# A change to a kernel

A Trainium2 kernel in raw Bass. Each change is traced through the code before it is run; then its result is given, and at the end why.

## The inputs

From the reference program:

~~~python
kernel_name = 'mk_adj_resnorm_d1_adj_r2_edb933'
_drawn_inputs = setup_inputs
def setup_inputs(seed: int=0):
    np.random.seed(seed)
    _w = jnp.asarray
    def _rec_inputs():
        import jax
        import jax.numpy as jnp
        _gk = jax.random.key(seed)
        x = 7.22e-05 + 1 * jax.random.normal(jax.random.fold_in(_gk, 1), (32, 256, 512), jnp.float32)
        _w = (1.0 + jnp.arange(256, dtype=jnp.float32)) ** (-0.5)
        _w = _w / _w.mean()
        _pij = jnp.clip(0.015625 * _w[:, None] * _w[None, :], 0.0, 1.0)
        _a = jax.random.uniform(jax.random.fold_in(_gk, 2), (256, 256)) < _pij
        _a = jnp.logical_or(_a, jnp.eye(256, dtype=bool))
        _af = _a.astype(jnp.float32)
        adj = _af
        return (x, adj)
    x, adj = _rec_inputs()
    def _L0_gnn_setup():
        import jax, jax.numpy as jnp
        import numpy as np
        EPS = 1e-08
        def _row_stochastic_causal(A, causal_mask):
            A = A * causal_mask
            deg = jnp.maximum(A.sum(axis=-1, keepdims=True), EPS)
            return A / deg
        key = jax.random.key(seed)
        k = jax.random.split(key, 5)
        B, N, D = (4, 1024, 512)
        s = 1.0 / np.sqrt(D)
        h = jax.random.normal(k[0], (B, N, D), dtype=jnp.float32)
        W_lang = jax.random.normal(k[1], (D, D), dtype=jnp.float32) * s
        W_grav = jax.random.normal(k[2], (D, D), dtype=jnp.float32) * s
        W_V = jax.random.normal(k[3], (D, D), dtype=jnp.float32) * s
        W_O = jax.random.normal(k[4], (D, D), dtype=jnp.float32) * s
        causal_mask = jnp.tril(jnp.ones((N, N), dtype=jnp.float32))
        gate_logit = jnp.zeros((), jnp.float32)
        log_sigma = jnp.zeros((), jnp.float32)
        return {'h': h, 'causal_mask': causal_mask, 'W_lang': W_lang, 'W_grav': W_grav, 'W_V': W_V, 'W_O': W_O, 'gate_logit': gate_logit, 'log_sigma': log_sigma}
    _L0_gnn_all = _L0_gnn_setup()
    _L0_gnn_in = {k: v for k, v in _L0_gnn_all.items() if k in ('W_lang', 'W_grav', 'W_V', 'W_O', 'gate_logit', 'log_sigma')}
    del _L0_gnn_all
    return {'x': x, 'adj': adj, 'L0_gnn_W_lang': _L0_gnn_in['W_lang'], 'L0_gnn_W_grav': _L0_gnn_in['W_grav'], 'L0_gnn_W_V': _L0_gnn_in['W_V'], 'L0_gnn_W_O': _L0_gnn_in['W_O'], 'L0_gnn_gate_logit': _L0_gnn_in['gate_logit'], 'L0_gnn_log_sigma': _L0_gnn_in['log_sigma']}
def setup_inputs(seed=0):
    import zlib
    import numpy as np
    out = dict(_drawn_inputs(seed))
    spreads = {}
    factors = {}
    for name, (base, spread) in spreads.items():
        noise = np.random.default_rng([zlib.crc32(name.encode()), seed]).standard_normal(out[name].shape)
        drawn = base * np.exp(spread * noise) if base else spread * noise
        out[name] = jnp.asarray(drawn.astype(out[name].dtype))
    for name, factor in factors.items():
        out[name] = (out[name] * factor).astype(out[name].dtype)
    return out
~~~

## The kernel

This version passes the check below.

~~~python
from contextlib import ExitStack
import concourse.bass as bass
from concourse import mybir
F32 = mybir.dt.float32
F32R = mybir.dt.float32r
ALU = mybir.AluOpType
ACT = mybir.ActivationFunctionType
EPS = 1e-8
LN_EPS = 1e-5
P = 128
L, G = 0, 1
def gnn_resnorm(nc, x, adj, w_lang, w_grav, w_v, w_o, gate_logit, log_sigma, out):
    B, N, D = x.shape
    NT, DT = N // P, D // P
    assert N == 256 and D == 512 and B % 4 == 0
    PAIRS = B // 2
    WIDE = 2 * N
    BLK = 32
    x_v = x.rearrange("b (t p) d -> b p t d", p=P)
    out_v = out.rearrange("b (t p) d -> b p t d", p=P)
    def upto(pair, per_pair, k):
        return pair * per_pair + k
    with ExitStack() as ctx:
        def sb(name, shape, dt=F32):
            return ctx.enter_context(nc.sbuf_tensor(name, shape, dt))
        def sem(name):
            return ctx.enter_context(nc.semaphore(name))
        x_nat = sb("x_nat", [P, 2, NT, D])
        x_blk = sb("x_blk", [P, 2, N // BLK, P])
        hT_raw = sb("hT_raw", [P, DT, N])
        hT_hi = [sb(f"hT_hi{i}", [P, DT, 2, N], F32R) for i in range(2)]
        hT_lo = [sb(f"hT_lo{i}", [P, DT, 2, N], F32R) for i in range(2)]
        p_hi = sb("p_hi", [P, 2, DT, 2, N], F32R)
        p_lo = sb("p_lo", [P, 2, DT, 2, N], F32R)
        v_hi = sb("v_hi", [P, 2, NT, D], F32R)
        v_lo = sb("v_lo", [P, 2, NT, D], F32R)
        m_hi = sb("m_hi", [P, 2, DT, D], F32R)
        m_lo = sb("m_lo", [P, 2, DT, D], F32R)
        md_hi = sb("md_hi", [P, 2, DT, P], F32R)
        wvo_hi = sb("wvo_hi", [P, DT, D], F32R)
        wvo_lo = sb("wvo_lo", [P, DT, D], F32R)
        xs = sb("xs", [P, 2, NT, 2, N])
        work = sb("work", [P, 2, 6, WIDE])
        kt_hi = sb("kt_hi", [P, NT, N], F32R)
        kt_lo = sb("kt_lo", [P, NT, N], F32R)
        y = sb("y", [P, 2, NT, D])
        adj_off = sb("adj_off", [P, NT, N])
        ident = sb("ident", [P, P])
        ones = sb("ones", [P, P])
        junk_d = sb("junk_d", [P, 2, NT, P])
        junk_a = sb("junk_a", [P, NT, D])
        r_wide = sb("r_wide", [P, 2, NT, P])
        x_diag = sb("x_diag", [P, 2, 2, NT])
        norm2 = sb("norm2", [P, 2, NT])
        norm = sb("norm", [P, 2, NT])
        rnorm = sb("rnorm", [P, 2, NT])
        floor = sb("floor", [P, 2, 2, NT])
        sums = sb("sums", [P, 2, 2, NT])
        den = sb("den", [P, 2, 2, NT])
        rden = sb("rden", [P, 2, 2, NT])
        coef = sb("coef", [P, 2, 2, NT])
        share = sb("share", [P, 2, NT])
        half = sb("half", [P, NT])
        minus_half = sb("minus_half", [P, NT])
        one_by_d = sb("one_by_d", [P, NT])
        minus_one_by_d = sb("minus_one_by_d", [P, NT])
        eps_row = sb("eps_row", [P, NT])
        ln_eps_row = sb("ln_eps_row", [P, NT])
        msq = sb("msq", [P, 2, NT])
        shift = sb("shift", [P, 2, NT])
        row_sum = sb("row_sum", [P, 2, NT])
        minus_mean = sb("minus_mean", [P, 2, NT])
        row_sq = sb("row_sq", [P, 2, NT])
        var = sb("var", [P, 2, NT])
        rstd = sb("rstd", [P, 2, NT])
        scal = sb("scal", [P, 8])
        GL, SG, E, RADJ, BL, BG = range(6)
        K, GK = GL, E
        def wk(b, what):
            return work[:, b, what, :]
        def wk_t(b, what):
            return work[:, b, what, :].rearrange("p (t n) -> p t n", t=NT)
        CONSTANTS = ((ones, 1.0), (half, 0.5), (minus_half, -0.5), (floor, EPS), (one_by_d, 1.0 / D),
                     (minus_one_by_d, -1.0 / D), (eps_row, EPS), (ln_eps_row, LN_EPS))
        flat = work[:].rearrange("p b k d -> p (b k) d")
        raw = [flat[:, DT * i:DT * (i + 1)] for i in range(3)] + [y[:].rearrange("p b t d -> p (b t) d")]
        w_parts = {}
        for g in (L, G):
            w_parts[g] = tuple(t[:, g].rearrange("p k g n -> p k (g n)") for t in (p_hi, p_lo))
        w_parts[2] = tuple(t[:].rearrange("p b t d -> p (b t) d") for t in (v_hi, v_lo))
        woT = tuple(t[:].rearrange("p k b n -> p k (b n)") for t in (hT_hi[1], hT_lo[1]))
        bank = [ctx.enter_context(nc.psum_tensor(f"bank{i}", [P, WIDE], F32)) for i in range(8)]
        proj_bank = bank[0:3]
        turn_bank = bank[3]
        x_bank = bank[4:6]
        gl_bank = bank[6]
        gg_bank = bank[7]
        x_loaded = [sem(f"x_loaded{b}") for b in range(2)]
        blk_loaded = sem("blk_loaded")
        w_loaded = [[sem(f"w_loaded{i}{h}") for h in range(2)] for i in range(3)]
        adj_loaded = sem("adj_loaded")
        scal_loaded = sem("scal_loaded")
        y_moved = [sem(f"y_moved{b}") for b in range(2)]
        warm_ready = sem("warm_ready")
        zeroed = sem("zeroed")
        ident_ready = sem("ident_ready")
        consts_ready = sem("consts_ready")
        adj_ready = sem("adj_ready")
        scal_exp = sem("scal_exp")
        scal_steps = sem("scal_steps")
        w_hi_ready = sem("w_hi_ready")
        w_lo_ready = sem("w_lo_ready")
        v_split = sem("v_split")
        prep_done = sem("prep_done")
        prep_hi = sem("prep_hi")
        prep_lo = sem("prep_lo")
        turned = sem("turned")
        hT_hi_ready = sem("hT_hi_ready")
        hT_ready = sem("hT_ready")
        proj_done = sem("proj_done")
        proj_hi = sem("proj_hi")
        proj_ready = sem("proj_ready")
        x_done = sem("x_done")
        x_saved = sem("x_saved")
        diag_ready = sem("diag_ready")
        centred = sem("centred")
        norm2_ready = sem("norm2_ready")
        r_ready = sem("r_ready")
        pool_steps = sem("pool_steps")
        gramT_done = sem("gramT_done")
        gram_ready = sem("gram_ready")
        rcol_done = sem("rcol_done")
        radj_ready = sem("radj_ready")
        exp_done = sem("exp_done")
        sums_ready = sem("sums_ready")
        coef_steps = sem("coef_steps")
        gk_ready = sem("gk_ready")
        k_ready = sem("k_ready")
        kt_done = sem("kt_done")
        kt_hi_ready = sem("kt_hi_ready")
        kt_ready = sem("kt_ready")
        out_done = sem("out_done")
        y_ready = sem("y_ready")
        mean_ready = sem("mean_ready")
        sq_ready = sem("sq_ready")
        ln_steps = sem("ln_steps")
        ln_ready = sem("ln_ready")
        normed = sem("normed")
        block = ctx.enter_context(nc.Block())
        UPPER, MIRROR, WO_TURN, WVO = range(4)
        prep_units = [(UPPER, L, i) for i in range(DT)] + [(UPPER, G, 0)]
        for i in range(1, DT):
            prep_units += [(MIRROR, L, i), (WO_TURN, None, i - 1)]
            if i == DT - 1:
                prep_units += [(WO_TURN, None, i)]
            prep_units += [(UPPER, G, i)]
        for i in range(1, DT):
            prep_units += [(MIRROR, G, i), (WVO, None, i - 1)]
        prep_units += [(WVO, None, DT - 1)]
        PREP = len(prep_units)
        TURN_AT = {prep_units.index((UPPER, G, 1)): 0, prep_units.index((WVO, None, 0)): 1}
        SPLIT_AT = {prep_units.index((UPPER, G, 2)): 0, prep_units.index((WVO, None, 1)): 1}
        def prepared(kind, g, i):
            return prep_units.index((kind, g, i)) + 1
        def upto_unit(u):
            return sum(kind != MIRROR for kind, _, _ in prep_units[:u + 1])
        def tail_bank(b, t):
            return (turn_bank, x_bank[0], x_bank[1], gg_bank)[2 * b + t]
        def pbank(k):
            return proj_bank[(PREP + k) % 3]
        def in_order(cols):
            return cols.rearrange("p (j k a) -> p j k a", j=DT, k=DT)
        def by_feature(cols):
            return cols.rearrange("p (k j a) -> p j k a", j=DT, k=DT)
        PV = 2 * DT + 2 * NT
        BLKS = 16 * 2 * (P // BLK)
        LOOPS = (PAIRS - 2) // 2
        WARM = 14
        def load_w(queue, i, w, h):
            queue.dma_start(raw[i][:, 2 * h:2 * h + 2],
                            w.rearrange("(h k p) d -> h p k d", h=2, p=P)[h]).then_inc(w_loaded[i][h], 16)
        @block.sync
        def _(sp):
            def load_x(pair, b):
                sp.dma_start(x_nat[:, b], x_v[2 * pair + b]).then_inc(x_loaded[b], 16)
            def load_blocks(pair):
                n = N // BLK
                for j in range(P // BLK):
                    for b in range(2):
                        rows = x[2 * pair + b].rearrange("(i c) d -> c i d", c=BLK)[:, :, j * P:(j + 1) * P]
                        sp.dma_start(x_blk[j * BLK:(j + 1) * BLK, b], rows).then_inc(blk_loaded, 16)
            def store(pair, b):
                sp.wait_ge(normed, upto(pair, 4, 2 * b + 2))
                sp.dma_start(out_v[2 * pair + b], y[:, b]).then_inc(y_moved[b], 16)
            load_w(sp, L, w_lang, 0)
            for h in range(2):
                load_w(sp, G, w_grav, h)
            for b in range(2):
                sp.dma_start(y[:, b], w_o.rearrange("(b k p) d -> b p k d", b=2, p=P)[b]).then_inc(y_moved[b], 16)
            load_blocks(0)
            sp.dma_start(adj_off[:], adj.rearrange("(t p) m -> p t m", p=P)).then_inc(adj_loaded, 16)
            sp.dma_start(scal[:, 0:1], gate_logit.partition_broadcast(P)).then_inc(scal_loaded, 16)
            sp.dma_start(scal[:, 1:2], log_sigma.partition_broadcast(P)).then_inc(scal_loaded, 16)
            for b in range(2):
                load_x(0, b)
            for p in range(2):
                sp.wait_ge(turned, 2 * p + 2)
                load_blocks(p + 1)
            def pair(p, last=False):
                for b in range(2):
                    sp.wait_ge(y_ready, upto(p - 1, 4, 2 * b + 2))
                    load_x(p, b)
                    store(p - 1, b)
                if not last:
                    sp.wait_ge(turned, upto(p, 2, 4))
                    load_blocks(p + 2)
            with sp.Fori(1, PAIRS - 2, 1) as p:
                pair(p)
            pair(PAIRS - 2, last=True)
            pair(PAIRS - 1, last=True)
            for b in range(2):
                store(PAIRS - 1, b)
            for b in range(2):
                sp.wait_ge(y_moved[b], 16 * (PAIRS + 1))
        @block.gpsimd
        def _(pool):
            nc.gpsimd.memset(kt_hi[:].bitcast(F32), 0.0).then_inc(warm_ready, 1)
            nc.gpsimd.memset(ident[:], 0.0).then_inc(zeroed, 1)
            pool.wait_ge(zeroed, 1)
            nc.gpsimd.affine_select(out=ident[:], in_=ident[:], compare_op=ALU.not_equal, fill=1.0, base=0,
                                    pattern=[[-1, P]], channel_multiplier=1).then_inc(ident_ready, 1)
            for tile, value in CONSTANTS:
                nc.gpsimd.memset(tile[:], value).then_inc(consts_ready, 1)
            for h in range(2):
                pool.wait_ge(w_loaded[L][h], 16)
            for h in range(2):
                load_w(pool, 2, w_v, h)
            for k in range(DT):
                pool.wait_ge(w_loaded[2][k // 2], 16)
                nc.gpsimd.tensor_copy(by_feature(w_parts[2][0][:, k]), in_order(raw[2][:, k])).then_inc(v_split, 1)
                pool.wait_ge(v_split, 2 * k + 1)
                nc.gpsimd.tensor_tensor(by_feature(w_parts[2][1][:, k]), in_order(raw[2][:, k]),
                                        by_feature(w_parts[2][0][:, k]).bitcast(F32),
                                        ALU.subtract).then_inc(v_split, 1)
            pool.wait_ge(adj_loaded, 16)
            for t in range(NT):
                nc.gpsimd.affine_select(out=adj_off[:, t], in_=adj_off[:, t], compare_op=ALU.not_equal, fill=0.0,
                                        base=t * P, pattern=[[-1, N]], channel_multiplier=1).then_inc(adj_ready, 1)
            def norms(p, b):
                done = upto(p, 6, 3 * b)
                pool.wait_ge(norm2_ready, upto(p, 2, b + 1))
                nc.gpsimd.tensor_tensor(rnorm[:, b], norm2[:, b], minus_half[:], ALU.pow).then_inc(pool_steps, 1)
                nc.gpsimd.tensor_tensor(norm[:, b], norm2[:, b], half[:], ALU.pow).then_inc(pool_steps, 1)
                pool.wait_ge(pool_steps, done + 1)
                for t in range(NT):
                    nc.gpsimd.tensor_tensor(r_wide[:, b, t], ones[:], rnorm[:, b, t:t + 1].broadcast_to([P, P]),
                                            ALU.mult).then_inc(r_ready, 1)
                pool.wait_ge(pool_steps, done + 2)
                nc.gpsimd.tensor_tensor(floor[:, b, L], norm[:, b], eps_row[:], ALU.mult).then_inc(pool_steps, 1)
            def layer_norm(q, b):
                done = upto(q, 6, 3 * b)
                pool.wait_ge(y_ready, upto(q, 4, 2 * b + 2))
                nc.gpsimd.tensor_tensor(minus_mean[:, b], row_sum[:, b], minus_one_by_d[:],
                                        ALU.mult).then_inc(mean_ready, 1)
                pool.wait_ge(sq_ready, upto(q, 4, 2 * b + 2))
                nc.gpsimd.tensor_tensor(msq[:, b], row_sq[:, b], one_by_d[:], ALU.mult).then_inc(ln_steps, 1)
                pool.wait_ge(ln_steps, done + 1)
                nc.gpsimd.tensor_tensor(var[:, b], msq[:, b], ln_eps_row[:], ALU.add).then_inc(ln_steps, 1)
                pool.wait_ge(ln_steps, done + 2)
                nc.gpsimd.tensor_tensor(rstd[:, b], var[:, b], minus_half[:], ALU.pow).then_inc(ln_steps, 1)
                pool.wait_ge(ln_steps, done + 3)
                nc.gpsimd.tensor_tensor(shift[:, b], minus_mean[:, b], rstd[:, b], ALU.mult).then_inc(ln_ready, 1)
            pool.wait_ge(consts_ready, len(CONSTANTS))
            for b in range(2):
                norms(0, b)
            def pair(p):
                for b in range(2):
                    layer_norm(p - 1, b)
                for b in range(2):
                    norms(p, b)
            with pool.Fori(1, PAIRS, 1) as p:
                pair(p)
            for b in range(2):
                layer_norm(PAIRS - 1, b)
        @block.scalar
        def _(act):
            load_w(act, L, w_lang, 1)
            def turn_hi(p, parity, b):
                act.wait_ge(turned, upto(p, 2, b + 1))
                nc.scalar.copy(hT_hi[parity][:, :, b, :], hT_raw[:]).then_inc(hT_hi_ready, 1)
            def weight_hi(i, k):
                act.wait_ge(w_loaded[i][k // 2], 16)
                nc.scalar.copy(by_feature(w_parts[i][0][:, k]), in_order(raw[i][:, k])).then_inc(w_hi_ready, 1)
            def prep_hi_part(u):
                kind, g, i = prep_units[u]
                src = proj_bank[u % 3]
                if kind == MIRROR:
                    return
                act.wait_ge(prep_done, u + 1)
                if kind == UPPER:
                    nc.scalar.copy(m_hi[:, g, i, i * P:], src[:, i * P:])
                    nc.scalar.mul(md_hi[:, g, i], src[:, i * P:(i + 1) * P], 0.5).then_inc(prep_hi, 1)
                else:
                    dst = woT[0][:, i] if kind == WO_TURN else wvo_hi[:, i]
                    nc.scalar.copy(dst, src[:]).then_inc(prep_hi, 1)
            for k in range(DT):
                weight_hi(L, k)
            for u in range(PREP):
                if u in SPLIT_AT:
                    turn_hi(0, 0, SPLIT_AT[u])
                prep_hi_part(u)
                kind, g, i = prep_units[u]
                if kind == UPPER and g == L:
                    weight_hi(G, i)
            act.wait_ge(scal_loaded, 32)
            nc.scalar.activation(scal[:, 2:3], scal[:, 0:1], ACT.Exp, scale=-1.0).then_inc(scal_exp, 1)
            nc.scalar.activation(scal[:, 3:4], scal[:, 1:2], ACT.Exp).then_inc(scal_exp, 1)
            def proj_hi_part(p, k):
                act.wait_ge(proj_done, upto(p, PV, k + 1))
                src = pbank(k)
                if k < 2 * DT:
                    dst = p_hi[:, :, k // 2, k % 2, :]
                    src = src[:].rearrange("p (b n) -> p b n", b=2)
                else:
                    b, t = divmod(k - 2 * DT, NT)
                    dst, src = v_hi[:, b, t], src[:]
                nc.scalar.copy(dst, src).then_inc(proj_hi, 1)
            def save_x(p, b, t):
                act.wait_ge(x_done, upto(p, 4, 2 * b + t + 1))
                nc.scalar.copy(xs[:, b, t], x_bank[t][:].rearrange("p (g n) -> p g n", g=2)).then_inc(x_saved, 1)
            def gauss(q, b):
                act.wait_ge(gram_ready, upto(q, 4, 2 * b + 2))
                nc.scalar.activation(wk(b, E), wk(b, SG), ACT.Exp, scale=scal[:, 6:7]).then_inc(exp_done, 1)
            def gauss_scaled(q, b):
                act.wait_ge(coef_steps, upto(q, 6, 3 * b + 3))
                for t in range(NT):
                    nc.scalar.activation(wk_t(b, GK)[:, t], wk_t(b, BG)[:, t], ACT.Copy,
                                         scale=coef[:, b, G, t:t + 1]).then_inc(gk_ready, 1)
            def kt_hi_part(q, b):
                act.wait_ge(kt_done, upto(q, 2, b + 1))
                nc.scalar.copy(kt_hi[:], gl_bank[:].rearrange("p (t n) -> p t n", t=NT)).then_inc(kt_hi_ready, 1)
            def squares(q, b):
                act.wait_ge(mean_ready, upto(q, 2, b + 1))
                for t in range(NT):
                    nc.scalar.activation(junk_a[:, t], y[:, b, t], ACT.Square, bias=minus_mean[:, b, t:t + 1],
                                         accum_out=row_sq[:, b, t:t + 1]).then_inc(sq_ready, 1)
            def normalise(q, b):
                act.wait_ge(ln_ready, upto(q, 2, b + 1))
                for t in range(NT):
                    nc.scalar.activation(y[:, b, t], y[:, b, t], ACT.Identity, bias=shift[:, b, t:t + 1],
                                         scale=rstd[:, b, t:t + 1]).then_inc(normed, 1)
            def pair(p, parity, first=False, last=False):
                q, tail = p - 1, not first
                proj_hi_part(p, 0)
                proj_hi_part(p, 1)
                if tail:
                    kt_hi_part(q, 0)
                proj_hi_part(p, 2)
                proj_hi_part(p, 3)
                if tail:
                    gauss(q, 1)
                if not last:
                    turn_hi(p + 1, 1 - parity, 0)
                proj_hi_part(p, 4)
                if tail:
                    squares(q, 0)
                proj_hi_part(p, 5)
                if tail:
                    gauss_scaled(q, 1)
                proj_hi_part(p, 6)
                proj_hi_part(p, 7)
                if tail:
                    kt_hi_part(q, 1)
                if last:
                    normalise(q, 0)
                    return
                turn_hi(p + 1, 1 - parity, 1)
                proj_hi_part(p, 8)
                if tail:
                    normalise(q, 0)
                save_x(p, 0, 0)
                save_x(p, 0, 1)
                if tail:
                    squares(q, 1)
                proj_hi_part(p, 9)
                if tail:
                    normalise(q, 1)
                proj_hi_part(p, 10)
                gauss(p, 0)
                proj_hi_part(p, 11)
                save_x(p, 1, 0)
                gauss_scaled(p, 0)
                save_x(p, 1, 1)
            pair(0, 0, first=True)
            with act.Fori(0, LOOPS, 1) as i:
                pair(2 * i + 1, 1)
                pair(2 * i + 2, 0)
            p = PAIRS - 1
            pair(p, 1, last=True)
            save_x(p, 0, 0)
            save_x(p, 0, 1)
            squares(p - 1, 1)
            save_x(p, 1, 0)
            save_x(p, 1, 1)
            normalise(p - 1, 1)
            proj_hi_part(p, 8)
            gauss(p, 0)
            proj_hi_part(p, 9)
            proj_hi_part(p, 10)
            gauss_scaled(p, 0)
            proj_hi_part(p, 11)
            gauss(p, 1)
            kt_hi_part(p, 0)
            gauss_scaled(p, 1)
            kt_hi_part(p, 1)
            squares(p, 0)
            normalise(p, 0)
            squares(p, 1)
            normalise(p, 1)
        @block.vector
        def _(dve):
            def turn(p, b, first=False):
                if b == 0:
                    dve.wait_ge(blk_loaded, upto(p, BLKS, BLKS))
                if not first:
                    dve.wait_ge(hT_ready, upto(p, 2, b))
                nc.vector.transpose(hT_raw[:].rearrange("p k (i c) -> p k i c", c=BLK),
                                    x_blk[:, b].rearrange("p i (k a) -> p k i a", a=BLK)).then_inc(turned, 1)
            def turn_lo(p, parity, b):
                dve.wait_ge(hT_hi_ready, upto(p, 2, b + 1))
                nc.vector.tensor_tensor(hT_lo[parity][:, :, b, :], hT_raw[:],
                                        hT_hi[parity][:, :, b, :].bitcast(F32), ALU.subtract).then_inc(hT_ready, 1)
            def weight_lo(i, k):
                dve.wait_ge(w_hi_ready, DT * i + k + 1)
                nc.vector.tensor_tensor(by_feature(w_parts[i][1][:, k]), in_order(raw[i][:, k]),
                                        by_feature(w_parts[i][0][:, k]).bitcast(F32),
                                        ALU.subtract).then_inc(w_lo_ready, 1)
            def prep_lo_part(u):
                kind, g, i = prep_units[u]
                src = proj_bank[u % 3]
                a, e = i * P, (i + 1) * P
                if kind == MIRROR:
                    dve.wait_ge(prep_done, u + 1)
                    nc.vector.tensor_copy(m_hi[:, g, i, 0:a], src[:, 0:a]).then_inc(prep_lo, 1)
                    return
                dve.wait_ge(prep_hi, upto_unit(u))
                if kind == UPPER:
                    if e < D:
                        nc.vector.tensor_tensor(m_lo[:, g, i, e:], src[:, e:], m_hi[:, g, i, e:].bitcast(F32),
                                                ALU.subtract)
                    nc.vector.scalar_tensor_tensor(out=m_lo[:, g, i, a:e], in0=src[:, a:e], scalar=0.5,
                                                   in1=md_hi[:, g, i].bitcast(F32), op0=ALU.mult,
                                                   op1=ALU.subtract).then_inc(prep_lo, 1)
                else:
                    hi, lo = (woT[0][:, i], woT[1][:, i]) if kind == WO_TURN else (wvo_hi[:, i], wvo_lo[:, i])
                    nc.vector.tensor_tensor(lo, src[:], hi.bitcast(F32), ALU.subtract).then_inc(prep_lo, 1)
            for k in range(DT):
                weight_lo(L, k)
            for u in range(PREP):
                prep_lo_part(u)
                kind, g, i = prep_units[u]
                if kind == UPPER and g == L:
                    weight_lo(G, i)
                if u in SPLIT_AT:
                    turn_lo(0, 0, SPLIT_AT[u])
                if u in TURN_AT:
                    turn(0, TURN_AT[u], first=(TURN_AT[u] == 0))
            dve.wait_ge(scal_exp, 2)
            nc.vector.tensor_scalar(scal[:, 4:5], scal[:, 2:3], 1.0, None, ALU.add).then_inc(scal_steps, 1)
            nc.vector.tensor_tensor(scal[:, 5:6], scal[:, 3:4], scal[:, 3:4], ALU.mult).then_inc(scal_steps, 1)
            dve.wait_ge(scal_steps, 2)
            nc.vector.reciprocal(scal[:, 7:8], scal[:, 4:5]).then_inc(scal_steps, 1)
            nc.vector.reciprocal(scal[:, 6:7], scal[:, 5:6]).then_inc(scal_steps, 1)
            dve.wait_ge(scal_steps, 4)
            for t in range(NT):
                nc.vector.tensor_copy(share[:, L, t:t + 1], scal[:, 7:8]).then_inc(scal_steps, 1)
                nc.vector.tensor_scalar(share[:, G, t:t + 1], scal[:, 7:8], -1.0, 1.0, ALU.mult,
                                        ALU.add).then_inc(scal_steps, 1)
            def proj_lo_part(p, k):
                dve.wait_ge(proj_hi, upto(p, PV, k + 1))
                src = pbank(k)
                if k < 2 * DT:
                    hi, dst = p_hi[:, :, k // 2, k % 2, :], p_lo[:, :, k // 2, k % 2, :]
                    src = src[:].rearrange("p (b n) -> p b n", b=2)
                else:
                    b, t = divmod(k - 2 * DT, NT)
                    hi, dst, src = v_hi[:, b, t], v_lo[:, b, t], src[:]
                nc.vector.tensor_tensor(dst, src, hi.bitcast(F32), ALU.subtract).then_inc(proj_ready, 1)
            def diagonal(p, b):
                dve.wait_ge(x_saved, upto(p, 4, 2 * b + 2))
                for g in (G, L):
                    for t in range(NT):
                        ins = nc.vector.tensor_tensor_reduce(
                            out=junk_d[:, g, t], in0=xs[:, b, t, g, t * P:(t + 1) * P], in1=ident[:], scale=1.0,
                            scalar=0.0, op0=ALU.mult, op1=ALU.add, accum_out=x_diag[:, b, g, t:t + 1])
                ins.then_inc(diag_ready, 1)
                dve.wait_ge(diag_ready, upto(p, 2, b + 1))
                nc.vector.tensor_scalar(norm2[:, b], x_diag[:, b, L], 2.0, EPS * EPS, ALU.mult,
                                        ALU.max).then_inc(norm2_ready, 1)
                for t in range(NT):
                    nc.vector.tensor_scalar(xs[:, b, t, G], xs[:, b, t, G], x_diag[:, b, G, t:t + 1], None,
                                            ALU.subtract).then_inc(centred, 1)
            def gram(q, b, g):
                dve.wait_ge(gramT_done, upto(q, 4, 2 * b + g + 1))
                src = (gl_bank, gg_bank)[g]
                nc.vector.tensor_tensor(wk_t(b, (GL, SG)[g]), src[:].rearrange("p (t n) -> p t n", t=NT),
                                        xs[:, b, :, g], ALU.add).then_inc(gram_ready, 1)
            def gauss_masked(q, b):
                dve.wait_ge(exp_done, upto(q, 2, b + 1))
                for t in range(NT):
                    nc.vector.scalar_tensor_tensor(
                        out=wk_t(b, BG)[:, t], in0=wk_t(b, E)[:, t], scalar=1.0, in1=adj_off[:, t], op0=ALU.min,
                        op1=ALU.mult, accum_out=sums[:, b, G, t:t + 1]).then_inc(sums_ready, 1)
            def cosine_masked(q, b):
                dve.wait_ge(rcol_done, upto(q, 2, b + 1))
                nc.vector.tensor_tensor(wk_t(b, RADJ), gg_bank[:, 0:N].unsqueeze(1).broadcast_to([P, NT, N]),
                                        adj_off[:], ALU.mult).then_inc(radj_ready, 1)
                dve.wait_ge(radj_ready, upto(q, 2, b + 1))
                for t in range(NT):
                    nc.vector.scalar_tensor_tensor(
                        out=wk_t(b, BL)[:, t], in0=wk_t(b, GL)[:, t], scalar=0.0, in1=wk_t(b, RADJ)[:, t],
                        op0=ALU.max, op1=ALU.mult, accum_out=sums[:, b, L, t:t + 1]).then_inc(sums_ready, 1)
            def row_factors(q, b):
                done = upto(q, 6, 3 * b)
                dve.wait_ge(sums_ready, upto(q, 8, 4 * b + 4))
                dve.wait_ge(pool_steps, upto(q, 6, 3 * b + 3))
                nc.vector.tensor_tensor(den[:, b], sums[:, b], floor[:, b], ALU.max).then_inc(coef_steps, 1)
                dve.wait_ge(coef_steps, done + 1)
                nc.vector.reciprocal(rden[:, b], den[:, b]).then_inc(coef_steps, 1)
                dve.wait_ge(coef_steps, done + 2)
                nc.vector.tensor_tensor(coef[:, b], rden[:, b], share[:], ALU.mult).then_inc(coef_steps, 1)
            def kernel_sum(q, b):
                dve.wait_ge(coef_steps, upto(q, 6, 3 * b + 3))
                for t in range(NT):
                    dve.wait_ge(gk_ready, upto(q, 4, 2 * b + t + 1))
                    nc.vector.scalar_tensor_tensor(
                        out=wk_t(b, K)[:, t], in0=wk_t(b, BL)[:, t], scalar=coef[:, b, L, t:t + 1],
                        in1=wk_t(b, GK)[:, t], op0=ALU.mult, op1=ALU.add).then_inc(k_ready, 1)
            def kt_lo_part(q, b):
                dve.wait_ge(kt_hi_ready, upto(q, 2, b + 1))
                nc.vector.tensor_tensor(kt_lo[:], gl_bank[:].rearrange("p (t n) -> p t n", t=NT),
                                        kt_hi[:].bitcast(F32), ALU.subtract).then_inc(kt_ready, 1)
            def residual(q, b, t, bank=turn_bank):
                dve.wait_ge(out_done, upto(q, 4, 2 * b + t + 1))
                if t == 0:
                    dve.wait_ge(x_loaded[b], 16 * (q + 1))
                    dve.wait_ge(y_moved[b], 16 * (q + 1))
                nc.vector.scalar_tensor_tensor(
                    out=y[:, b, t], in0=bank[:], scalar=1.0, in1=x_nat[:, b, t], op0=ALU.mult,
                    op1=ALU.add, accum_out=row_sum[:, b, t:t + 1]).then_inc(y_ready, 1)
            def pair(p, parity, first=False, last=False):
                q, tail = p - 1, not first
                proj_lo_part(p, 0)
                proj_lo_part(p, 1)
                if tail:
                    kt_lo_part(q, 0)
                if not last:
                    turn(p + 1, 0)
                proj_lo_part(p, 2)
                proj_lo_part(p, 3)
                if tail:
                    gram(q, 1, L)
                    gram(q, 1, G)
                    residual(q, 0, 0)
                proj_lo_part(p, 4)
                if not last:
                    turn_lo(p + 1, 1 - parity, 0)
                    turn(p + 1, 1)
                if tail:
                    gauss_masked(q, 1)
                    residual(q, 0, 1)
                    cosine_masked(q, 1)
                    row_factors(q, 1)
                proj_lo_part(p, 5)
                if tail:
                    kernel_sum(q, 1)
                proj_lo_part(p, 6)
                proj_lo_part(p, 7)
                if tail:
                    kt_lo_part(q, 1)
                if last:
                    return
                proj_lo_part(p, 8)
                turn_lo(p + 1, 1 - parity, 1)
                if tail:
                    residual(q, 1, 0)
                    residual(q, 1, 1)
                diagonal(p, 0)
                proj_lo_part(p, 9)
                proj_lo_part(p, 10)
                gram(p, 0, L)
                gram(p, 0, G)
                gauss_masked(p, 0)
                proj_lo_part(p, 11)
                cosine_masked(p, 0)
                row_factors(p, 0)
                kernel_sum(p, 0)
                diagonal(p, 1)
            dve.wait_ge(adj_ready, NT)
            dve.wait_ge(scal_steps, 8)
            pair(0, 0, first=True)
            with dve.Fori(0, LOOPS, 1) as i:
                pair(2 * i + 1, 1)
                pair(2 * i + 2, 0)
            p = PAIRS - 1
            pair(p, 1, last=True)
            residual(p - 1, 1, 0)
            residual(p - 1, 1, 1)
            diagonal(p, 0)
            diagonal(p, 1)
            proj_lo_part(p, 8)
            gram(p, 0, L)
            gram(p, 0, G)
            proj_lo_part(p, 9)
            gauss_masked(p, 0)
            cosine_masked(p, 0)
            row_factors(p, 0)
            proj_lo_part(p, 10)
            kernel_sum(p, 0)
            gram(p, 1, L)
            gram(p, 1, G)
            proj_lo_part(p, 11)
            gauss_masked(p, 1)
            kt_lo_part(p, 0)
            cosine_masked(p, 1)
            row_factors(p, 1)
            kernel_sum(p, 1)
            for b in range(2):
                if b == 1:
                    kt_lo_part(p, 1)
                for t in range(NT):
                    residual(p, b, t, tail_bank(b, t))
        @block.tensor
        def _(pe):
            def products(dst, steps):
                for n, (lhsT, rhs) in enumerate(steps):
                    last = pe.matmul(dst, lhsT, rhs, start=(n == 0), stop=(n == len(steps) - 1))
                return last
            def three_products(rows, stationary, moving, cols=slice(None)):
                (sh, sl), (mh, ml) = stationary, moving
                return [s for r in range(DT) for s in ((sh[:, r, rows], mh[:, r, cols]), (sh[:, r, rows], ml[:, r, cols]),
                                                       (sl[:, r, rows], mh[:, r, cols]))]
            def prepare(u):
                kind, g, i = prep_units[u]
                dst = proj_bank[u % 3]
                rows = slice(i * P, (i + 1) * P)
                if u >= 3:
                    pe.wait_ge(prep_lo, u - 2)
                if kind == UPPER:
                    cols = slice(i * P, D)
                    steps = three_products(rows, w_parts[g], w_parts[g], cols)
                    for n, (lhsT, rhs) in enumerate(steps):
                        if i == 0 and n % 3 == 0:
                            pe.wait_ge(w_lo_ready, DT * g + n // 3 + 1)
                        last = pe.matmul(dst[:, cols], lhsT, rhs, start=(n == 0), stop=(n == len(steps) - 1))
                elif kind == MIRROR:
                    pe.wait_ge(prep_lo, prepared(UPPER, g, i - 1))
                    for r in range(i):
                        last = pe.transpose(dst[:, r * P:(r + 1) * P], m_hi[:, g, r, rows].bitcast(F32), ident[:])
                elif kind == WO_TURN:
                    for b in range(2):
                        pe.wait_ge(y_moved[b], 16)
                    for r in range(DT):
                        last = pe.transpose(dst[:, r * P:(r + 1) * P], raw[3][:, r, rows], ident[:])
                else:
                    if i == 0:
                        pe.wait_ge(v_split, 2 * DT)
                        pe.wait_ge(prep_lo, prepared(WO_TURN, None, DT - 1))
                    last = products(dst[:], three_products(rows, w_parts[2], woT))
                last.then_inc(prep_done, 1)
            pe.wait_ge(warm_ready, 1)
            for n in range(WARM):
                pe.matmul(gg_bank[:], kt_hi[:, 0, 0:P], kt_hi[:].rearrange("p t n -> p (t n)"), start=True, stop=True)
            pe.wait_ge(ident_ready, 1)
            for u in range(PREP):
                prepare(u)
            def project(p, parity, k, first):
                j, g = divmod(k, 2)
                if k == 0:
                    pe.wait_ge(hT_ready, upto(p, 2, 2))
                if not (first and k < 3):
                    pe.wait_ge(proj_ready, upto(p, PV, k - 2))
                else:
                    pe.wait_ge(prep_lo, PREP - 2 + k)
                hi = [hT_hi[parity][:, i].rearrange("p b n -> p (b n)") for i in range(DT)]
                lo = [hT_lo[parity][:, i].rearrange("p b n -> p (b n)") for i in range(DT)]
                c = slice(j * P, (j + 1) * P)
                steps = []
                for i in range(DT):
                    steps.append((m_hi[:, g, i, c], lo[i]))
                    if i <= j:
                        steps.append((m_hi[:, g, i, c] if i < j else md_hi[:, g, i], hi[i]))
                        steps.append((m_lo[:, g, i, c], hi[i]))
                products(pbank(k)[:], steps).then_inc(proj_done, 1)
            def value(p, parity, b, t):
                k = 2 * DT + NT * b + t
                pe.wait_ge(proj_ready, upto(p, PV, k - 2))
                rows = slice(t * P, (t + 1) * P)
                steps = []
                for i in range(DT):
                    hi, lo = hT_hi[parity][:, i, b, rows], hT_lo[parity][:, i, b, rows]
                    steps += [(hi, wvo_hi[:, i]), (hi, wvo_lo[:, i]), (lo, wvo_hi[:, i])]
                products(pbank(k)[:], steps).then_inc(proj_done, 1)
            def x_tile(p, parity, b, t):
                n = upto(p, 4, 2 * b + t)
                if b == 0 and t == 0:
                    pe.wait_ge(proj_ready, upto(p, PV, 2 * DT))
                if not (type(n) is int and n < 2):
                    pe.wait_ge(x_saved, n - 1)
                steps = []
                for i in range(DT):
                    lhsT = hT_hi[parity][:, i, b, t * P:(t + 1) * P]
                    steps += [(lhsT, part[:, b, i].rearrange("p g n -> p (g n)")) for part in (p_hi, p_lo)]
                products(x_bank[t][:], steps).then_inc(x_done, 1)
            def gram_turn(q, b, g):
                if g == L:
                    pe.wait_ge(x_saved, upto(q, 4, 2 * b + 2))
                else:
                    pe.wait_ge(centred, upto(q, 4, 2 * b + 2))
                dst = (gl_bank, gg_bank)[g]
                for t in range(NT):
                    for u in range(NT):
                        last = pe.transpose(dst[:, t * N + u * P:t * N + (u + 1) * P],
                                            xs[:, b, u, g, t * P:(t + 1) * P], ident[:])
                last.then_inc(gramT_done, 1)
            def r_turn(q, b):
                pe.wait_ge(r_ready, upto(q, 4, 2 * b + 2))
                pe.wait_ge(gram_ready, upto(q, 4, 2 * b + 2))
                for t in range(NT):
                    last = pe.transpose(gg_bank[:, t * P:(t + 1) * P], r_wide[:, b, t], ident[:])
                last.then_inc(rcol_done, 1)
            def k_turn(q, b):
                pe.wait_ge(k_ready, upto(q, 4, 2 * b + 2))
                for u in range(NT):
                    for t in range(NT):
                        last = pe.transpose(gl_bank[:, u * N + t * P:u * N + (t + 1) * P],
                                            wk_t(b, K)[:, t, u * P:(u + 1) * P], ident[:])
                last.then_inc(kt_done, 1)
            def k_times_v(q, b, t, bank_free=None, count=None, bank=turn_bank):
                if t == 0:
                    pe.wait_ge(kt_ready, upto(q, 2, b + 1))
                if bank_free is not None:
                    pe.wait_ge(bank_free, count)
                steps = []
                for u in range(NT):
                    hi, lo = kt_hi[:, u, t * P:(t + 1) * P], kt_lo[:, u, t * P:(t + 1) * P]
                    steps += [(hi, v_hi[:, b, u]), (hi, v_lo[:, b, u]), (lo, v_hi[:, b, u])]
                products(bank[:], steps).then_inc(out_done, 1)
            def pair(p, parity, first=False, last=False):
                q, tail = p - 1, not first
                project(p, parity, 0, first)
                project(p, parity, 1, first)
                if tail:
                    k_turn(q, 0)
                project(p, parity, 2, first)
                project(p, parity, 3, first)
                if tail:
                    k_times_v(q, 0, 0)
                    gram_turn(q, 1, L)
                    gram_turn(q, 1, G)
                project(p, parity, 4, first)
                if tail:
                    k_times_v(q, 0, 1, y_ready, upto(q, 4, 1))
                    r_turn(q, 1)
                project(p, parity, 5, first)
                project(p, parity, 6, first)
                project(p, parity, 7, first)
                if tail:
                    k_turn(q, 1)
                if last:
                    return
                value(p, parity, 0, 0)
                if tail:
                    k_times_v(q, 1, 0, y_ready, upto(q, 4, 2))
                x_tile(p, parity, 0, 0)
                if tail:
                    k_times_v(q, 1, 1, y_ready, upto(q, 4, 3))
                x_tile(p, parity, 0, 1)
                if tail:
                    pe.wait_ge(y_ready, upto(q, 4, 4))
                value(p, parity, 0, 1)
                value(p, parity, 1, 0)
                gram_turn(p, 0, L)
                gram_turn(p, 0, G)
                value(p, parity, 1, 1)
                r_turn(p, 0)
                x_tile(p, parity, 1, 0)
                x_tile(p, parity, 1, 1)
            pair(0, 0, first=True)
            with pe.Fori(0, LOOPS, 1) as i:
                pair(2 * i + 1, 1)
                pair(2 * i + 2, 0)
            p = PAIRS - 1
            pair(p, 1, last=True)
            x_tile(p, 1, 0, 0)
            k_times_v(p - 1, 1, 0, y_ready, upto(p - 1, 4, 2))
            x_tile(p, 1, 0, 1)
            k_times_v(p - 1, 1, 1, y_ready, upto(p - 1, 4, 3))
            x_tile(p, 1, 1, 0)
            x_tile(p, 1, 1, 1)
            value(p, 1, 0, 0)
            gram_turn(p, 0, L)
            gram_turn(p, 0, G)
            value(p, 1, 0, 1)
            r_turn(p, 0)
            value(p, 1, 1, 0)
            pe.wait_ge(gram_ready, upto(p, 4, 1))
            gram_turn(p, 1, L)
            pe.wait_ge(radj_ready, upto(p, 2, 1))
            gram_turn(p, 1, G)
            value(p, 1, 1, 1)
            pe.wait_ge(gram_ready, upto(p, 4, 3))
            k_turn(p, 0)
            r_turn(p, 1)
            pe.wait_ge(proj_ready, upto(p, PV, PV))
            for b in range(2):
                if b == 1:
                    k_turn(p, 1)
                for t in range(NT):
                    k_times_v(p, b, t, y_ready, upto(p, 4, 0), tail_bank(b, t))
_INS = ['x', 'adj', 'L0_gnn_W_lang', 'L0_gnn_W_grav', 'L0_gnn_W_V', 'L0_gnn_W_O', 'L0_gnn_gate_logit',
        'L0_gnn_log_sigma']
def kernel(**inputs):
    import numpy as _np
    import concourse.bacc as _bacc
    from concourse.bass_utils import run_bass_kernel_spmd as _run
    nc = _bacc.Bacc("TRN2", target_bir_lowering=False, num_devices=1)
    arrays, args = {}, []
    for name in _INS:
        a = _np.ascontiguousarray(inputs[name])
        arrays[f"in_{name}"] = a
        args.append(nc.dram_tensor(f"in_{name}", a.shape, mybir.dt.from_np(a.dtype), kind="ExternalInput").ap())
    out = nc.dram_tensor("out_y", arrays["in_x"].shape, F32, kind="ExternalOutput").ap()
    gnn_resnorm(nc, *args, out)
    r = _run(nc, [arrays], core_ids=[0])
    return r.results[0]["out_y"]
~~~

## The check

Each version is built for the chip and then run in the instruction-level simulator with its race detector on. The run must end, and the outputs must be finite and agree with the reference within bounds. A version can fail by a data race, a semaphore race, a deadlock, NaN or inf, wrong values, a read of memory that it has not written, or a refusal by the build. The simulator fills memory that was never written with NaN and refuses most reads of bytes that still belong to an earlier tile.

## Change 1, to the kernel above

~~~diff
--- before.py
+++ after.py
@@ -164,6 +164,8 @@
             return prep_units.index((kind, g, i)) + 1
         def upto_unit(u):
             return sum(kind != MIRROR for kind, _, _ in prep_units[:u + 1])
+        def r_bank(b):
+            return x_bank[1 - b]
         def tail_bank(b, t):
             return (turn_bank, x_bank[0], x_bank[1], gg_bank)[2 * b + t]
         def pbank(k):
@@ -511,10 +513,11 @@
                     nc.vector.scalar_tensor_tensor(
                         out=wk_t(b, BG)[:, t], in0=wk_t(b, E)[:, t], scalar=1.0, in1=adj_off[:, t], op0=ALU.min,
                         op1=ALU.mult, accum_out=sums[:, b, G, t:t + 1]).then_inc(sums_ready, 1)
+            def inverse_masked(q, b, src):
+                dve.wait_ge(rcol_done, upto(q, 2, b + 1))
+                nc.vector.tensor_tensor(wk_t(b, RADJ), src[:, 0:N].unsqueeze(1).broadcast_to([P, NT, N]),
+                                        adj_off[:], ALU.mult).then_inc(radj_ready, 1)
             def cosine_masked(q, b):
-                dve.wait_ge(rcol_done, upto(q, 2, b + 1))
-                nc.vector.tensor_tensor(wk_t(b, RADJ), gg_bank[:, 0:N].unsqueeze(1).broadcast_to([P, NT, N]),
-                                        adj_off[:], ALU.mult).then_inc(radj_ready, 1)
                 dve.wait_ge(radj_ready, upto(q, 2, b + 1))
                 for t in range(NT):
                     nc.vector.scalar_tensor_tensor(
@@ -561,6 +564,7 @@
                 if tail:
                     gram(q, 1, L)
                     gram(q, 1, G)
+                    inverse_masked(q, 1, r_bank(1))
                     residual(q, 0, 0)
                 proj_lo_part(p, 4)
                 if not last:
@@ -590,6 +594,7 @@
                 proj_lo_part(p, 10)
                 gram(p, 0, L)
                 gram(p, 0, G)
+                inverse_masked(p, 0, r_bank(0))
                 gauss_masked(p, 0)
                 proj_lo_part(p, 11)
                 cosine_masked(p, 0)
@@ -611,6 +616,7 @@
             proj_lo_part(p, 8)
             gram(p, 0, L)
             gram(p, 0, G)
+            inverse_masked(p, 0, r_bank(0))
             proj_lo_part(p, 9)
             gauss_masked(p, 0)
             cosine_masked(p, 0)
@@ -619,6 +625,7 @@
             kernel_sum(p, 0)
             gram(p, 1, L)
             gram(p, 1, G)
+            inverse_masked(p, 1, r_bank(1))
             proj_lo_part(p, 11)
             gauss_masked(p, 1)
             kt_lo_part(p, 0)
@@ -723,11 +730,10 @@
                         last = pe.transpose(dst[:, t * N + u * P:t * N + (u + 1) * P],
                                             xs[:, b, u, g, t * P:(t + 1) * P], ident[:])
                 last.then_inc(gramT_done, 1)
-            def r_turn(q, b):
+            def r_turn(q, b, dst):
                 pe.wait_ge(r_ready, upto(q, 4, 2 * b + 2))
-                pe.wait_ge(gram_ready, upto(q, 4, 2 * b + 2))
-                for t in range(NT):
-                    last = pe.transpose(gg_bank[:, t * P:(t + 1) * P], r_wide[:, b, t], ident[:])
+                for t in range(NT):
+                    last = pe.transpose(dst[:, t * P:(t + 1) * P], r_wide[:, b, t], ident[:])
                 last.then_inc(rcol_done, 1)
             def k_turn(q, b):
                 pe.wait_ge(k_ready, upto(q, 4, 2 * b + 2))
@@ -758,10 +764,10 @@
                     k_times_v(q, 0, 0)
                     gram_turn(q, 1, L)
                     gram_turn(q, 1, G)
+                    r_turn(q, 1, r_bank(1))
                 project(p, parity, 4, first)
                 if tail:
                     k_times_v(q, 0, 1, y_ready, upto(q, 4, 1))
-                    r_turn(q, 1)
                 project(p, parity, 5, first)
                 project(p, parity, 6, first)
                 project(p, parity, 7, first)
@@ -782,9 +788,10 @@
                 value(p, parity, 1, 0)
                 gram_turn(p, 0, L)
                 gram_turn(p, 0, G)
+                r_turn(p, 0, r_bank(0))
                 value(p, parity, 1, 1)
-                r_turn(p, 0)
                 x_tile(p, parity, 1, 0)
+                pe.wait_ge(radj_ready, upto(p, 2, 1))
                 x_tile(p, parity, 1, 1)
             pair(0, 0, first=True)
             with pe.Fori(0, LOOPS, 1) as i:
@@ -801,17 +808,17 @@
             value(p, 1, 0, 0)
             gram_turn(p, 0, L)
             gram_turn(p, 0, G)
+            pe.wait_ge(x_saved, upto(p, 4, 4))
+            r_turn(p, 0, r_bank(0))
             value(p, 1, 0, 1)
-            r_turn(p, 0)
             value(p, 1, 1, 0)
-            pe.wait_ge(gram_ready, upto(p, 4, 1))
+            pe.wait_ge(gram_ready, upto(p, 4, 2))
             gram_turn(p, 1, L)
-            pe.wait_ge(radj_ready, upto(p, 2, 1))
             gram_turn(p, 1, G)
+            r_turn(p, 1, r_bank(1))
             value(p, 1, 1, 1)
             pe.wait_ge(gram_ready, upto(p, 4, 3))
             k_turn(p, 0)
-            r_turn(p, 1)
             pe.wait_ge(proj_ready, upto(p, PV, PV))
             for b in range(2):
                 if b == 1:
~~~

### Trace

1. The hunks in order.
   - New `r_bank(b)` returns `x_bank[1 - b]`: b=0 gives bank5, b=1 gives bank4.
   - DVE: `cosine_masked` loses its first instruction. That becomes `inverse_masked(q, b, src)`, which waits `rcol_done`, reads `src[:, 0:N]`, writes `work[RADJ]` and increments `radj_ready`.
   - DVE `pair`: `inverse_masked(q, 1, ..)` follows `gram(q, 1, G)`, and `inverse_masked(p, 0, ..)` follows `gram(p, 0, G)`.
   - DVE epilogue: the same two calls after each `gram(.., G)`.
   - PE `r_turn` takes `dst` and loses `wait_ge(gram_ready, 4q+2b+2)`.
   - PE `pair`: both `r_turn` calls move right after `gram_turn(.., G)`, and a `radj_ready` wait for 2p+1 precedes `x_tile(p, parity, 1, 1)`.
   - PE epilogue: an `x_saved` 4p+4 wait and `r_turn(p, 0)` after the first gram turns. The `gram_ready` wait rises from 4p+1 to 4p+2, the `radj_ready` wait goes, and `r_turn(p, 1)` moves up.

2. Bank5, batch 0 of a steady pair: can `r_turn(p, 0)` overwrite an unsaved X tile? The last writer is `x_tile(p, 0, 1)`, saved by ACT `save_x(p, 0, 1)`, which brings `x_saved` to 4p+2. `gram_turn(p, 0, L)` waits `x_saved >= 4p+2` earlier on PE. For p=0 that is 2, for p=1 it is 6, for p=14 it is 58. ACT's read is finished.

3. Next writer of bank5: `x_tile(p, parity, 1, 1)`. Its own `x_saved` wait says nothing about the DVE read. The new line `pe.wait_ge(radj_ready, upto(p, 2, 1))` stands before it: 1 for p=0, 3 for p=1. `radj_ready` gains two per pair, batch 0 first, so 2p+1 is exactly `inverse_masked(p, 0)`. Meanwhile `x_tile(p, parity, 1, 0)` writes bank4, a different bank from the one DVE is reading. Ordered.

4. Bank4, batch 1, carried into pair p with q=p-1. Its last X content is `x_tile(q, 1, 0)`. `gram_turn(q, 1, L)` waits `x_saved >= 4q+4`, covering both saves, before `r_turn(q, 1, bank4)`. The next writer is `x_tile(p, 0, 0)`, with no `radj_ready` wait. Can it hit DVE's read? It starts with `pe.wait_ge(proj_ready, upto(p, PV, 2 * DT))`, the eighth increment of pair p, from `proj_lo_part(p, 7)`. On DVE, `inverse_masked(q, 1)` comes before `proj_lo_part(p, 4)`, and `cosine_masked(q, 1)` waits `radj_ready >= 2q+2` before `proj_lo_part(p, 5)`. So `proj_ready` at 12p+8 implies the read has completed, by an explicit chain. For p=1 that is `radj_ready` 2 and `proj_ready` 20. The last pair has the same waits, as its `x_tile(p, 1, 0, 0)` follows `pair(.., last=True)`.

5. What went with the removed `gram_ready` wait? It guarded gg_bank from the R transposes, which no longer go there. The later writers of gg_bank and gl_bank need checking.
   - `gram_turn(q, 1, G)` in pair p rewrites gg_bank after `gram(q, 0, G)`. `k_turn(q, 0)` earlier on PE waits `k_ready`, which DVE raises after that read.
   - `gram_turn(p, 0, G)` follows `gram(q, 1, G)`. `k_turn(q, 1)` waits `k_ready >= 4q+4`, raised by `kernel_sum(q, 1)` after that read.
   - `k_turn(q, 1)` writes gl_bank, read by `gram(q, 1, L)`; the same wait covers it.
   - `gram_turn(p, 0, L)` follows `k_times_v(q, 1, 0)`, which waits `kt_ready`, so the K-transpose readers are done.

   Nothing is left uncovered.

6. Epilogue, p=15. The four X tiles are made first, so bank5 holds `x_tile(p, 1, 1)`. The new wait `x_saved >= 4p+4` = 64 covers its save before `r_turn(p, 0, bank5)`. `gram_turn(p, 1, L)` and `(.., G)` now wait `gram_ready` 62, meaning both batch-0 reads of gl_bank and gg_bank are done; the dropped `radj_ready` wait protected only gg_bank's old R content. `r_turn(p, 1, bank4)` writes a bank saved by the same 64.

7. Tail banks: `k_times_v(p, 0, 1)` uses bank4 and `k_times_v(p, 1, 0)` uses bank5. Is `inverse_masked(p, 1)`'s read of bank4 over? PE waits `proj_ready >= upto(p, PV, PV)` = 192, incremented by `proj_lo_part(p, 11)`, queued on DVE directly after `inverse_masked(p, 1)`. This rests on DVE completing in order. The Trainium skill's PSUM page calls the VectorE queue strict FIFO, and its VectorE page says the next operation does not start until the pipe empties. The increment is attached to the later instruction, so PE's write follows the read. The page's warning about stale same-engine reads concerns RAW, not this WAR. Bank5 is safer: `k_turn(p, 1)` needs `kernel_sum(p, 1)`.

8. RAW through RADJ: `inverse_masked` writes `work[RADJ]`, and `cosine_masked` still waits `radj_ready >= 2q+b+1` before reading. In the epilogue `cosine_masked(p, 0)` waits 31 and `cosine_masked(p, 1)` waits 32. The earlier write to RADJ could meet weights in `raw`: unit 3 lies in raw[0] and unit 9 in raw[2]. DVE's own `weight_lo(L, ..)` is complete by then, since PE waits `w_lo_ready` 4 in prep unit 0, whose `prep_hi` DVE has awaited, and `adj_ready`, raised by Pool after its `v_split` work, precedes `pair(0, 0)`. PE's `v_split` 8 wait also precedes the WVO units, whose `prep_hi` DVE has awaited. Closed.

9. Deadlock from the earlier `r_turn`? In a steady pair, `r_turn(p, 0)` needs `r_ready` 4p+2, from Pool after `norm2_ready` 2p+1, from `diagonal(p, 0)`, which DVE runs before `proj_lo_part(p, 9)`. Pool first does both `layer_norm(p - 1, b)`, needing `residual(q, 1, 1)` (DVE, before `diagonal`) and `squares(q, 1)` (ACT, before `proj_hi_part(p, 9)`). None waits for `value(p, 1, 1)`. PE's new wait needs `inverse_masked(p, 0)`, which precedes `gauss_masked` and needs `rcol_done` and the gram turns, already issued. In pair p, `r_turn(q, 1)` needs Pool's `norms(q, 1)`, independent of pair p.

   Epilogue: ACT performs all `save_x` before `proj_hi_part(p, 8)`, so 64 arrives without `r_turn`. `r_turn(p, 1)` needs `diagonal(p, 1)`, which DVE runs before `proj_lo_part(p, 8)`. No cycle.

10. Legality and buffers: transposes write fp32 into PSUM columns 0:256, and DVE reads exactly those, with one PSUM input, the other being `adj_off` in SBUF. `x_tile` and `k_times_v` restart with `start=True`, so leftover bits do not matter. `r_wide[:, b]` is rewritten by `norms(p+1, b)`, which follows X saves of pair p+1, after `r_turn` on PE. Each semaphore keeps a single incrementing engine with unchanged counts.

11. All values are the same quantities, moved to other banks. The riskiest new access is `x_tile(p, 0, 0)` overwriting bank4 after `inverse_masked(q, 1)`; `pe.wait_ge(proj_ready, upto(p, PV, 2 * DT))` closes it, with the DVE-order argument of step 7 second. The forecast is a pass.

Verdict before the run: it passes the check (chance of passing: 92 in 100).

### Result

The version passed the check.

## Why change 1 passed

A near version failed with a data race:

~~~text
PsumBankConflict: PSUM bank conflict (core 0): PE WRITE(bank5) and the earlier Activation READ(bank5) both use PSUM bank 5, partitions 0-31, and nothing orders them: the earlier instruction is Activation instruction #557 and engine PE is only synchronized with Activation instructions through #555.
Prior Instruction I-764 : ACT TensorCopy wait:S[x_done]>=64 out=[dt.float32@xs_set+1536:[[2048, 128], [1, 512]]] in=[dt.float32@bank5_set:[[512, 128], [1, 512]]]  update:S[x_saved]++1
[cut]
~~~

From that version to this one:

~~~diff
--- before.py
+++ after.py
@@ -809,4 +809,5 @@
             gram_turn(p, 0, L)
             gram_turn(p, 0, G)
+            pe.wait_ge(x_saved, upto(p, 4, 4))
             r_turn(p, 0, r_bank(0))
             value(p, 1, 0, 1)
~~~

The riskiest place is the last pair, p = 15. There PE issues all four X tiles first, so bank5 (`x_bank[1]`) holds `x_tile(p, 1, 1, 1)` when `r_turn(p, 0, r_bank(0))` overwrites it. No earlier `x_saved` wait in that stretch asks for more than 4·15+2 = 62, the count in `gram_turn(p, 0, L)` and in `x_tile(p, 1, 1, 1)` itself, and 62 covers only the batch 0 saves. The added `pe.wait_ge(x_saved, upto(p, 4, 4))` asks for 64, the increment of `save_x(p, 1, 1)`.

The near version differs by that one line. Its message names PE's write to bank5 against Activation #557, a copy of bank5 that waits `x_done` >= 64 and increments `x_saved`: that save. PE was synchronized only through #555. The printed part of the message shows no PE instruction, but `r_turn(p, 0, ..)` is the only PE write to bank5 between `x_tile(p, 1, 1, 1)` and the wait for 64 in `gram_turn(p, 1, L)`.

In a steady pair `r_turn(p, 0, ..)` precedes `x_tile(p, parity, 1, 1)`, so 4p+2 suffices. The later `radj_ready` wait for 2p+1 then keeps that X tile off DVE's read. In the kernel before the change R went to `gg_bank`, behind `gram_ready`.

The deciding rule is on the Trainium skill's PSUM page: two engines must not touch one bank and quadrant at once, reads included. The message applies it.

The trace in hindsight. Step 6 decided it: "The new wait `x_saved >= 4p+4` = 64 covers its save", and the near run shows that this line is needed. The recount agrees: `gram_ready` 62, `proj_ready` 12·15+12 = 192, and 20 for p = 1.

Step 7 rests on DVE order rather than a wait tied to the read of bank4. The skill sentence it uses is qualified there: a next operation that is not held starts earlier. The pass shows the checker accepts that order and settles nothing about the chip. The pass also settles, for the simulator, the bank4 chain of step 4 and the no-cycle argument of step 9.

To carry over. When a result is moved into a PSUM bank that another stage uses, recount in the epilogue as well as in the loop which tile the bank last held, and check that the writer's wait reaches that tile's reader.
